# A change to a kernel

A Trainium2 kernel in raw Bass. Each change is traced through the code before it is run; then its result is given, and at the end why.

## The inputs

From the reference program:

~~~python
kernel_name = 'mk_flamingo_gated_d2_seqx_r4_29f782'
~~~

The reference program's inputs, by name, type and shape:

~~~text
x: float32 [8, 256, 256]
ctx_1024: float32 [8, 77, 256]
mask_1x1xSxS2_bk1: bool [1, 1, 256, 77]
g_xattn: float32 [2]
g_ffn: float32 [2]
L0_xattn_Wq: float32 [256, 256]
L0_xattn_bq: float32 [256]
L0_xattn_Wk: float32 [256, 256]
L0_xattn_bk: float32 [256]
L0_xattn_Wv: float32 [256, 256]
L0_xattn_bv: float32 [256]
L0_xattn_Wp: float32 [256, 256]
L0_xattn_bp: float32 [256]
L0_ffn_input_patterns: float32 [2048, 256]
L0_ffn_process_input_weights: float32 [1024, 2048]
L0_ffn_process_values: float32 [1024, 128]
L0_ffn_output_input_weights: float32 [2048, 128]
L0_ffn_output_patterns: float32 [2048, 256]
L1_xattn_Wq: float32 [256, 256]
L1_xattn_bq: float32 [256]
L1_xattn_Wk: float32 [256, 256]
L1_xattn_bk: float32 [256]
L1_xattn_Wv: float32 [256, 256]
L1_xattn_bv: float32 [256]
L1_xattn_Wo: float32 [256, 256]
L1_xattn_bo: float32 [256]
L1_ffn_gate_w: float32 [16, 256]
L1_ffn_Wg: float32 [16, 512, 256]
L1_ffn_Wu: float32 [16, 512, 256]
L1_ffn_Wd: float32 [16, 256, 512]
L1_ffn_Ws_g: float32 [512, 256]
L1_ffn_Ws_u: float32 [512, 256]
L1_ffn_Ws_d: float32 [256, 512]
~~~

## The kernel

This version passes the check below. Parts that the changes do not touch are left out, as marked.

~~~python
from contextlib import ExitStack
import concourse.bass as bass
from concourse import mybir
from concourse.alu_op_type import AluOpType as ALU
ACT = mybir.ActivationFunctionType
AX = mybir.AxisListType.X
F32 = mybir.dt.float32
BF16 = mybir.dt.bfloat16
F32R = mybir.dt.float32r
U16 = mybir.dt.uint16
U8 = mybir.dt.uint8
U32 = mybir.dt.uint32
I32 = mybir.dt.int32
P = 128
B, S, D = 8, 256, 256
T = B * S
DC = D // P
# ... lines 18 to 23 left out
E, F, CAP = 16, 512, 32
FC = F // P
# ... lines 26 to 30 left out
def flamingo_kernel(nc, x_d, ctx_d, gates_d, mask_d, maskT_d, const_d, kone_d,
                    ropeA_d, ropeB_d, attn_d, pat_d, piw_d,
                    pv_d, oiw_d, op_d, gate_d, wg_d, wu_d, wd_d, sg_d, su_d, sd_d, out_d):
    with ExitStack() as ctx:
        def sem(name):
            return ctx.enter_context(nc.semaphore(name))
        starts = {}
        def rounded(name, where, at, cols):
            t = nc.alloc_sbuf_tensor_at(name, [P, cols], F32R, offset=starts[where] + 4 * at)
            return t[:, :]
        def region(name, cols):
            whole = ctx.enter_context(nc.sbuf_tensor(name, [P, cols], F32))
            starts[name] = nc.sbuf_base - 4 * cols
            at = [0]
            def take(n, start=None):
                lo = at[0] if start is None else start
# ... lines 47 to 54 stand in the diff
        qT = xnT_s[:, 0:2 * NG * S].rearrange("p (s g q) -> p s g q", s=2, g=NG)
        qraw = xnT_s[:, 1536:2304].rearrange("p (g q) -> p g q", g=NG)
        qrot = xnT_s[:, 2304:3072].rearrange("p (g q) -> p g q", g=NG)
        pcp = xnT_s[:, 3072:3072 + NP_]
# ... lines 59 to 65 stand in the diff
        pw, digit = cst[:, C_PW:C_DIG], cst[:, C_DIG:C_SEL]
        sel8, iota = cst[:, C_SEL:C_IOTA], cst[:, C_IOTA:C_HM]
        hmask, perm, gates = cst[:, C_HM:C_PERM], cst[:, C_PERM:C_GATE], cst[:, C_GATE:C_END]
        tg = keep(4)
        bn = keep(2 * 6).rearrange("p (t k) -> p t k", k=6)
        mv = keep(2 * 2).rearrange("p (t k) -> p t k", k=2)
        scrap, veps, rstd, mhalf, eps = keep(1), keep(2), keep(2), keep(2), keep(2)
        fbn = keep(2 * 6).rearrange("p (t k) -> p t k", k=6)
        fag = keep(2 * 2).rearrange("p (t k) -> p t k", k=2)
        fmv = keep(T // P * 2).rearrange("p (t k) -> p t k", k=2)
        fveps, frstd = keep(2), keep(T // P)
        ones_b = keep(64).bitcast(BF16)
        tri_b = keep(64).bitcast(BF16)
# ... lines 79 to 84 stand in the diff
        rden, ytmp = tk[:, 0:512], tk[:, 512:1024]
        tied, above, above_lo, eqb = (keep(64).bitcast(BF16) for _ in range(4))
        reached = xnT_s[:, 0:1024].bitcast(BF16).rearrange("p (c n) -> p c n", c=16)
        cntb = keep(4).bitcast(BF16)
        thr, pmax, mx8, mxd, rs8, dsum = (keep(8) for _ in range(6))
        wpad_s = keep(512)
        wpad = wpad_s.rearrange("p (c m) -> p c m", m=32)
        outp = keep(D)
        aggT = keep(8)
        mask_w, maskT_w = keep(2 * 20).bitcast(U32), keep(64).bitcast(U32)
        mask_u, maskT_u = mask_w.bitcast(U8).rearrange("p (t k) -> p t k", t=2), maskT_w.bitcast(U8)
        maskb = keep(80).bitcast(BF16).rearrange("p (t k) -> p t k", t=2)
        maskTb = keep(128).bitcast(BF16)
# ... lines 98 to 104 stand in the diff
        opt = big(16 * D, 0).rearrange("p (c n) -> p c n", c=16)
        kraw = big(NG * KB, 0).rearrange("p (g n) -> p g n", g=NG)
# ... lines 107 to 115 stand in the diff
        PT = vp(H * S, PT_AT).rearrange("p (h q) -> p h q", h=H)
        mpad_s = vp(2 * NG * P)
# ... lines 118 to 124 stand in the diff
        wv = awt[:, 1152:1664].rearrange("p (c m) -> p c m", c=DC)
        wp = awt[:, 1664:2176].rearrange("p (c m) -> p c m", c=DC)
        bv, bp, bq, bk = awt[:, 2176:2432], awt[:, 2432:2688], awt[:, 2688:2691], awt[:, 2691:2694]
        ctxT = att(DC * KB).rearrange("p (c n) -> p c n", c=DC)
        kT = att(NG * KB).rearrange("p (g n) -> p g n", g=NG)
        kbd = att(2 * NG * GH * SK).rearrange("p (s h k) -> p s h k", s=2, k=SK)
        rope = att(2 * S)
        ropeA, ropeB = rope[:, 0:S], rope[:, S:2 * S]
        attnT = att(DC * S).rearrange("p (c q) -> p c q", c=DC)
        kbr = rounded("kbr", "att", PAT_AT, NG * GH * SK).rearrange("p (h k) -> p h k", k=SK)
        pat_s = att(1024 + 368, PAT_AT)
        pat = pat_s[:, 0:1024].rearrange("p (s n) -> p s n", s=2)
        xhi = rounded("xhi", "keep", T // P * D, DC * T).rearrange("p (c t) -> p c t", c=DC)
# ... lines 138 to 149 stand in the diff
        posT = wpad_s[:, 0:256].rearrange("p (t m) -> p t m", t=2)
# ... lines 151 to 167 stand in the diff
        fstat_done, faggr_done, fmv_done, fveps_done, frstd_done = (sem("fstat_done"), sem("faggr_done"), sem("fmv_done"), sem("fveps_done"),
                                                                    sem("frstd_done"))
        stat_done, mv_done, veps_done, rstd_done = sem("stat_done"), sem("mv_done"), sem("veps_done"), sem("rstd_done")
        xn_done, xt_ps, xt_done = sem("xn_done"), sem("xt_ps"), sem("xt_done")
        k_ps, k_raw, k_perm, k_mulA, k_mulB, kT_done = (sem("k_ps"), sem("k_raw"), sem("k_perm"), sem("k_mulA"),
                                                        sem("k_mulB"), sem("kT_done"))
        v_ps, v_done = sem("v_ps"), sem("v_done")
        q_ps, q_raw, q_perm, q_mulA, q_mulB, q_done = (sem("q_ps"), sem("q_raw"), sem("q_perm"), sem("q_mulA"),
                                                       sem("q_mulB"), sem("q_done"))
        qr_done = sem("qr_done")
        kbd_done, rowmax_ps, rowmax_done = sem("kbd_done"), sem("rowmax_ps"), sem("rowmax_done")
        mT_ps, mT_done, score_ps, exp_done, pv_ps = (sem("mT_ps"), sem("mT_done"), sem("score_ps"), sem("exp_done"),
                                                     sem("pv_ps"))
        rden_done, attn_done, proj_ps, bias_done, x_done = (sem("rden_done"), sem("attn_done"), sem("proj_ps"),
                                                            sem("bias_done"), sem("x_done"))
        any_ps, any_done = sem("any_ps"), sem("any_done")
        xlo_done, pat_split = sem("xlo_done"), sem("pat_split")
        phi_done = sem("phi_done")
        ia_ps, ia_done = sem("ia_ps"), [sem(f"ia_done{j}") for j in range(4)]
        tk_step, tk_cnt, tk_tot = sem("tk_step"), sem("tk_cnt"), sem("tk_tot")
        pr_ps, pr_copied, pr_cols, pa_done = sem("pr_ps"), sem("pr_copied"), sem("pr_cols"), sem("pa_done")
        sm_dve, sm_pe, sm_act = sem("sm_dve"), sem("sm_pe"), sem("sm_act")
        agg_ps, agg_done, oa_ps, oa_done = sem("agg_ps"), sem("agg_done"), sem("oa_ps"), sem("oa_done")
        op_ps, op_copied, op_rows, x2_done = sem("op_ps"), sem("op_copied"), sem("op_rows"), sem("x2_done")
        logT_ps, logT_done = sem("logT_ps"), sem("logT_done")
        rt_dve, rt_pe, rt_act = sem("rt_dve"), sem("rt_pe"), sem("rt_act")
        g_done, gw_done, disp_ps, disp_done = sem("g_done"), sem("gw_done"), sem("disp_ps"), sem("disp_done")
        gwt_ps, gwt_done = sem("gwt_ps"), sem("gwt_done")
        gu_ps, gelu_done, h_done, down_ps, down_done = (sem("gu_ps"), sem("gelu_done"), sem("h_done"),
                                                        sem("down_ps"), sem("down_done"))
        comb_ps, y_done = sem("comb_ps"), sem("y_done")
        block = ctx.enter_context(nc.Block())
        def bslice(b):
            return bass.ds(b * S, S)
# ... lines 202 to 217 left out
        def _(sp):
            x_t = x_d.rearrange("(t p) d -> p t d", p=P)
            sp.dma_start(cst[:, 0:C_GATE], const_d).then_inc(const_in, 16)
            sp.dma_start(gates, gates_d).then_inc(const_in, 16)
            sp.dma_start(awt, attn_d[0, :, 0:2694]).then_inc(attn_in, 16)
            sp.dma_start(ctxT, ctx_d).then_inc(attn_in, 16)
            sp.dma_start(x_sb[:, 0:4, :], x_t[:, 0:4, :]).then_inc(x_in, 16)
            for s in range(2):
                sp.dma_start(kbd[GR:P, s, :, :], kone_d).then_inc(kone_in, 16)
            sp.dma_start(x_sb[:, 4:16, :], x_t[:, 4:16, :]).then_inc(x_rest_in, 16)
            sp.dma_start(mask_w, mask_d.rearrange("p t k -> p (t k)")).then_inc(mask_in, 16)
            sp.dma_start(maskT_w, maskT_d).then_inc(mask_in, 16)
            sp.dma_start(ropeA[0:GR, :], ropeA_d).then_inc(mask_in, 16)
            sp.dma_start(ropeB[0:GR, :], ropeB_d).then_inc(mask_in, 16)
            sp.dma_start(piw, piw_d).then_inc(piw_in, 16)
            sp.dma_start(pvt, pv_d).then_inc(piw_in, 16)
            sp.dma_start(oiw, oiw_d).then_inc(piw_in, 16)
            sp.wait_ge(proj_ps, B)
            sp.wait_ge(x_done, B)
            for s in range(2):
                sp.dma_start(pat[:, s], pat_d[s]).then_inc(pat_in[s], 16)
            sp.dma_start(awt, attn_d[1, :, 0:2694]).then_inc(attn_in, 16)
            sp.dma_start(gate, gate_d).then_inc(gate_in, 16)
            with sp.Fori(1, 4) as t:
                for s in range(2):
                    sp.wait_ge(pat_split, t * 2 + (s - 1))
                    sp.dma_start(pat[:, s], pat_d[t * 2 + s]).then_inc(pat_in[s], 16)
# ... lines 245 to 273 stand in the diff
                             x_sb[:, 2 * b:2 * b + 2, :]).then_inc(out_done, 16)
            sp.wait_ge(out_done, 16 * B)
        @block.gpsimd
        def _(pool):
# ... lines 278 to 283 left out
            pool.memset(wpad_s, 0.0).then_inc(cleared, 1)
# ... lines 285 to 309 left out
            def rotary_a(b):
                pool.wait_ge(q_raw, b + 1)
                pool.tensor_tensor(qrot[0:GR], qraw[0:GR], ropeA[0:GR].unsqueeze(1).to_broadcast([GR, NG, S]),
                                   ALU.mult).then_inc(q_mulA, 1)
            pool.wait_ge(cleared, 7)
            for layer in range(2):
# ... lines 316 to 319 left out
                if layer == 1:
                    for j in range(6):
                        g, nh = divmod(j, 2)
                        pool.wait_ge(k_raw, j + 1)
                        pool.tensor_tensor(
                            kT[0:GR, g, 308 * nh:308 * nh + 308].rearrange("p (b k) -> p b k", k=SK),
                            kraw[0:GR, g, 308 * nh:308 * nh + 308].rearrange("p (b k) -> p b k", k=SK),
                            ropeA[0:GR, 0:SK].unsqueeze(1).to_broadcast([GR, 4, SK]), ALU.mult).then_inc(k_mulA, 1)
# ... lines 328 to 344 left out
                    inv_std_second(8 * layer + b, b)
                if layer == 0:
# ... lines 347 to 352 stand in the diff
            act.activation(tg, gates, ACT.Tanh).then_inc(tanh_done, 1)
            def copy_xt(n, out, bank=2):
                act.wait_ge(xt_ps, n + 1)
                act.activation(out, ps[:, bank, :].rearrange("p (c t) -> p c t", c=DC), ACT.Copy
                               ).then_inc(xt_done, 1)
# ... lines 358 to 369 left out
            def round_q(i, s):
                act.wait_ge(q_done, i + 1)
                act.activation(qr[0:GR], qT[0:GR, s], ACT.Copy).then_inc(qr_done, 1)
            for layer in range(2):
# ... lines 374 to 383 left out
                def step(i, b, s, first, last, ahead, layer=layer):
# ... lines 385 to 393 left out
                    for k in range(4):
                        act.wait_ge(score_ps, i * 4 + (k + 1))
                        a = 3 + 2 * (k % 2)
                        act.activation(PT[0:SK, 4 * k:4 * k + 4, :],
                                       ps[0:SK, a:a + 2, :].rearrange("p a (h q) -> p (a h) q", h=2), ACT.Exp
# ... lines 399 to 404 stand in the diff
                with act.Fori(0, B // 2) as t:
                    for j in range(2):
                        b = t * 2 + j
                        copy_xt(b + 8, xhi[:, :, bslice(b)], bank=1 + j)
                with act.Fori(0, 4) as t:
# ... lines 410 to 419 left out
                act.activation(pcp, ps[:, 2:4, :].rearrange("p a n -> p (a n)"), ACT.Copy).then_inc(pr_copied, 1)
# ... lines 421 to 427 left out
                act.activation(outp, ps[:, 5, 0:D], ACT.Copy).then_inc(op_copied, 1)
            def gelu_half(u, f):
# ... lines 430 to 436 stand in the diff
                act.activation(logT, ps[0:E, 7, 0:S], ACT.Copy).then_inc(logT_done, 1)
# ... lines 438 to 445 stand in the diff
                    act.wait_ge(disp_ps, DC * b + c + 1)
                    act.activation(XT[:, :, c, 32 * b:32 * b + 32],
                                   ps[:, lo + c, :].rearrange("p (e s) -> p e s", e=E), ACT.Copy).then_inc(disp_done, 1)
                act.wait_ge(gwt_ps, b + 1)
# ... lines 450 to 471 stand in the diff
            def mm(out, lhsT, rhs, start=True, stop=True):
                return pe.matmul(out, lhsT, rhs, start=start, stop=stop, skip_group_check=True)
            def transpose_xn(n, src, bank=2):
                pe.wait_ge(xn_done, n * 2 + 2)
                for c in range(DC):
                    for t in range(2):
                        at = (c * 2 + t) * P
# ... lines 479 to 498 left out
            for layer in range(2):
# ... lines 500 to 508 left out
                def project_values():
                    for b in range(B):
                        bank = 7 if b % 2 == 0 else 0
# ... lines 512 to 519 left out
                if layer == 1:
# ... lines 521 to 528 left out
                    mm(ps[:, 7, 0:S], ones_b[0:SK, :], seen[0:SK, :]).then_inc(any_ps, 1)
# ... lines 530 to 532 left out
                pe.wait_ge(xt_done, 16 * layer + 1)
# ... lines 534 to 543 left out
                def step(i, b, s, first, last, ahead, layer=layer):
                    n = i + 8 * layer
                    def row_scores(t):
                        for g in range(NG):
                            bank = (3, 4, 5)[g] if t == 0 else (6, 7, 0)[g]
# ... lines 549 to 567 left out
                    for t in range(2):
# ... lines 569 to 572 left out
                        if not last:
                            if t == 0:
                                pe.wait_ge(xt_done, n + 2)
# ... lines 576 to 587 left out
                    def weigh_values(c):
                        bank = 7 if c == 0 else 0
# ... lines 590 to 619 left out
                for b in range(B):
                    pe.wait_ge(xt_done, b + 7)
                    if b >= 2:
                        pe.wait_ge(xlo_done, b - 1)
                    transpose_xn(b + 8, xn[:, b % 2], bank=1 + b % 2)
                pe.wait_ge(xt_done, 2 * B)
                pe.wait_ge(xlo_done, B)
                def four_chunks(t, first):
                    for u in range(4):
                        if u % 2 == 0:
                            pe.wait_ge(pat_split, t * 2 + (u // 2 + 1))
                        at = 256 * (u % 2)
# ... lines 632 to 643 left out
                def top_k(j, chunks):
                    n, base = 8 * chunks, (0, 20, 39)[j]
                    def count(first, more):
                        for half in range(2):
                            pe.wait_ge(tk_cnt, first + half)
# ... lines 649 to 657 left out
                    pe.wait_ge(tk_cnt, base + 18)
                    mm(ps[:, 7, 0:n], ones_b, cntb.unsqueeze(1).to_broadcast([P, chunks, 8]), True, False)
                    pe.wait_ge(tk_cnt, base + 19)
# ... lines 661 to 681 left out
                mm(ps[:, 6, 128:136], onesf[0:8, :], mxd[0:8, :]).then_inc(sm_pe, 1)
                pe.wait_ge(sm_dve, 7)
                mm(ps[:, 6, 136:144], onesf, dsum).then_inc(sm_pe, 1)
# ... lines 685 to 695 left out
                for c in range(16):
                    g = c % 4
                    ins = mm(ps[32 * g:32 * g + 32, 5, 0:D], wpad[:, c, :], opt[:, c, :], c < 4, c >= 12)
                ins.then_inc(op_ps, 1)
                pe.wait_ge(op_copied, 1)
                for b in range(B):
# ... lines 702 to 748 stand in the diff
            shared_half(8)
            shared_half(9)
# ... lines 751 to 757 left out
            for t in range(2):
                ins = pe.transpose(ps[:, 7, P * t:P * t + P], posm[:, P * t:P * t + P], ident)
# ... lines 760 to 766 stand in the diff
                if b == 0:
                    pe.wait_ge(h_done, 2 * B)
                elif b == 1:
                    pe.wait_ge(down_done, B)
                else:
                    pe.wait_ge(disp_done, DC * (b - 1))
# ... lines 773 to 780 left out
                for g in range(4):
                    for t in range(2):
                        at = S * (g % 2) + P * t
                        ins = pe.transpose(ps[:, lo + 2 + g // 2, at:at + P], GW[b % 2][:, t, P * g:P * g + P], ident)
                ins.then_inc(gwt_ps, 1)
            pe.wait_ge(disp_done, DC * B)
            pe.wait_ge(gwt_done, B)
            def four_experts(t, first):
# ... lines 789 to 807 stand in the diff
            for b in range(B):
                if b >= 2:
# ... lines 810 to 816 left out
        def _(dve):
# ... lines 818 to 828 left out
            def normalise(i, b, out):
                dve.wait_ge(rstd_done, i + 1)
                for t in range(2):
                    dve.tensor_scalar(out[:, t, :], x_sb[:, b * 2 + t, :], mv[:, t, 0:1], rstd[:, t:t + 1],
                                      ALU.subtract, ALU.mult).then_inc(xn_done, 1)
# ... lines 834 to 844 left out
            def normalise_second(i, b, out):
                dve.wait_ge(frstd_done, i + 1)
# ... lines 847 to 852 stand in the diff
                                  ps[:, 1, :].rearrange("p (t d) -> p t d", t=2),
                                  bp.unsqueeze(1).to_broadcast([P, 2, D]), ALU.add).then_inc(bias_done, 1)
# ... lines 855 to 859 left out
            def rotary_b(i, b, s):
                dve.wait_ge(q_perm, b + 1)
                dve.tensor_tensor(qT[0:GR, s], ps_all[0:GR, 1:3, :].rearrange("p a n -> p (a n)")[:, 0:NG * S]
                                  .rearrange("p (g q) -> p g q", g=NG),
                                  ropeB[0:GR].unsqueeze(1).to_broadcast([GR, NG, S]), ALU.mult).then_inc(q_mulB, 1)
# ... lines 865 to 867 left out
            for layer in range(2):
# ... lines 869 to 871 left out
                if layer == 0:
                    dve.tensor_scalar(bqs[0:GR], bq[0:GR], -0.25, None, ALU.mult).then_inc(bqs_done, 1)
# ... lines 874 to 885 left out
                if layer == 0:
                    dve.wait_ge(x_rest_in, 16)
                    dve.wait_ge(mask_in, 64)
                    dve.tensor_scalar(maskb[:, :, 0:SK], mask_u[:, :, 0:SK], MASKED, None, ALU.mult).then_inc(prepared, 1)
                    dve.tensor_scalar(maskTb, maskT_u, MASKED, None, ALU.mult).then_inc(prepared, 1)
                    dve.tensor_scalar(seen, maskT_u, -1.0, 1.0, ALU.mult, ALU.add).then_inc(prepared, 1)
# ... lines 892 to 907 left out
                def step(i, b, s, first, last, ahead, layer=layer):
# ... lines 909 to 924 left out
                        normalise(i + 2, b + 2, xn[:, s])
                    if not first:
# ... lines 927 to 932 stand in the diff
                        dve.wait_ge(pv_ps, i * 2 + (c + 1))
                        dve.reciprocal(rd, ps[:, bank, S:2 * S]).then_inc(rden_done, 1)
                        if layer == 0:
                            dve.wait_ge(rden_done, i * 2 + (c + 1))
                        else:
                            dve.wait_ge(rden_done, b * 4 + (2 * B + 2 * c + 1))
                            dve.tensor_tensor(rd, rd, anyv, ALU.mult).then_inc(rden_done, 1)
                            dve.wait_ge(rden_done, b * 4 + (2 * B + 2 * c + 2))
                        dve.tensor_tensor(attnT[:, c, :], ps[:, bank, 0:S], rd, ALU.mult).then_inc(attn_done, 1)
                    if last:
                        add_projection(i, b, layer)
                steps(dve, layer, step)
                dve.wait_ge(x_done, B * (layer + 1))
# ... lines 946 to 961 stand in the diff
                        dve.wait_ge(ia_ps, t * 16 + (8 * s - 8))
                    dve.tensor_copy(phi[:, s], pat[:, s]).then_inc(phi_done, 1)
                    dve.wait_ge(phi_done, t * 2 + (s + 1))
                    dve.tensor_tensor(plo[:, s], pat[:, s], phi[:, s], ALU.subtract).then_inc(pat_split, 1)
# ... lines 966 to 975 left out
                def top_k(j, data, chunks, k, out):
# ... lines 977 to 994 left out
                    def search(keys, tot0):
# ... lines 996 to 998 left out
                        for it in range(DIGITS):
                            dve.scalar_tensor_tensor(out=chunked(level), in0=digit.unsqueeze(2).to_broadcast([P, RADIX, 8]),
                                                     scalar=float(RADIX ** (DIGITS - 1 - it)),
                                                     in1=thr.unsqueeze(1).to_broadcast([P, RADIX, 8]),
                                                     op0=ALU.mult, op1=ALU.add).then_inc(tk_step, 1)
# ... lines 1004 to 1011 left out
                            dve.scalar_tensor_tensor(out=met, in0=ps[:, 7, 0:P], scalar=float(k), in1=level,
                                                     op0=ALU.is_ge, op1=ALU.mult).then_inc(tk_step, 1)
# ... lines 1014 to 1028 left out
                    dve.tensor_tensor(eq_, eq_, tied_, ALU.mult).then_inc(tk_cnt, 1)
# ... lines 1030 to 1038 left out
                dve.tensor_tensor(wpad[:, :, 0:8], acts.rearrange(chunk8, b=8), selm.rearrange(chunk8, b=8),
                                  ALU.mult).then_inc(tk_cnt, 1)
# ... lines 1041 to 1047 left out
                dve.tensor_scalar(mxd[0:8, :], ident[0:8, 0:8], mx8[0:8, 0:1], None, ALU.mult).then_inc(sm_dve, 1)
# ... lines 1049 to 1052 left out
                dve.tensor_tensor(g64, acts[:, 0:64].rearrange(chunk8, b=8), rs8.unsqueeze(1).to_broadcast([P, 8, 8]),
                                  ALU.subtract).then_inc(sm_dve, 1)
                dve.wait_ge(sm_act, 1)
                dve.tensor_tensor(s64, g64, s64, ALU.mult).then_inc(sm_dve, 1)
# ... lines 1057 to 1062 left out
                dve.tensor_tensor(s64, s64, rs8.unsqueeze(1).to_broadcast([P, 8, 8]), ALU.mult).then_inc(sm_dve, 1)
# ... lines 1064 to 1067 left out
                dve.tensor_tensor(wpad[:, :, 0:8], acts.rearrange(chunk8, b=8), selm.rearrange(chunk8, b=8),
                                  ALU.mult).then_inc(tk_cnt, 1)
                for b in range(B):
                    dve.wait_ge(op_rows, b + 1)
                    xt = x_sb[:, 2 * b:2 * b + 2, :]
                    dve.scalar_tensor_tensor(out=xt, in0=ps[:, 1 + b % 2, 0:D].unsqueeze(1).to_broadcast([P, 2, D]),
                                             scalar=tg[:, 2:3], in1=xt, op0=ALU.mult, op1=ALU.add
# ... lines 1075 to 1084 stand in the diff
                dve.scalar_tensor_tensor(out=xt, in0=ps[:, 4 + u % 2, :].rearrange("p (t d) -> p t d", t=2),
# ... lines 1086 to 1096 stand in the diff
                ins.then_inc(rt_dve, 1)
                dve.wait_ge(rt_dve, count[0])
            logits = ps[:, 7, 256:512].rearrange("p (t e) -> p t e", e=E)
            pr3 = probs.rearrange("p (t e) -> p t e", e=E)
# ... lines 1101 to 1123 left out
            route(dve.tensor_tensor_scan(cum, probs, work, 0.0, ALU.mult, ALU.add))
            route(dve.tensor_tensor(posm, cum, work, ALU.mult))
            shared_half(12)
            dve.wait_ge(rt_pe, 3)
# ... lines 1128 to 1134 stand in the diff
                    if b >= 2:
                        dve.wait_ge(disp_ps, DC * (b - 1))
                        dve.wait_ge(gw_done, 2 * (b - 1))
                    dve.tensor_tensor(G[s][:, t].rearrange("p (e s) -> p e s", e=E),
                                      iota.unsqueeze(1).to_broadcast([P, E, 32]),
                                      posT[:, t, E * b:E * b + E].unsqueeze(2).to_broadcast([P, E, 32]), ALU.is_equal
                                      ).then_inc(g_done, 1)
                for t in range(2):
                    dve.wait_ge(g_done, 2 * b + t + 1)
                    if b >= 2:
                        dve.wait_ge(gwt_ps, b - 1)
                    dve.tensor_tensor(GW[s][:, t].rearrange("p (e s) -> p e s", e=E),
# ... lines 1147 to 1156 stand in the diff
                dve.scalar_tensor_tensor(out=xt, in0=ps[:, 6 + b % 2, :].rearrange("p (t d) -> p t d", t=2),
                                         scalar=tg[:, 3:4], in1=xt, op0=ALU.mult, op1=ALU.add).then_inc(y_done, 1)
# ... lines 1159 to 1237 left out
~~~

## The check

Each version is built for the chip and then run in the instruction-level simulator with its race detector on. The run must end, and the outputs must be finite and agree with the reference within bounds. A version can fail by a data race, a semaphore race, a deadlock, NaN or inf, wrong values, a read of memory that it has not written, or a refusal by the build. The simulator fills memory that was never written with NaN and refuses most reads of bytes that still belong to an earlier tile. The race detector takes semaphore waits and drains, with what follows from them, as order. Queue order serves between TensorE's matmuls and transposes, except in the row-tile case below; on another engine it does not order a compute instruction's write after an earlier compute instruction's read, whatever the distance. It also counts as data races, when nothing orders them, two engines on one PSUM bank and 32-partition quadrant, reads included; two matmuls from different row tiles of one tiling mode into one bank and quadrant; and two Pool instructions in which different Q7 cores both read or both write the same 16 partitions, the cores being counted from each operand's start partition. A wait on an engine's compute instruction covers its earlier compute instructions. Most reads of SBUF or PSUM bytes last written under another tensor's name are refused, padding included.

## Change 1, to the kernel above

~~~diff
--- before.py
+++ after.py
@@ -47,8 +47,11 @@
                 at[0] = lo + n
                 assert at[0] <= cols, (name, at[0], cols)
                 return whole[:, lo:lo + n]
-            return take
-        keep = region("keep", 13900)
+            def used(multiple):
+                at[0] = -(-at[0] // multiple) * multiple
+                return at[0]
+            return take, used
+        keep, keep_used = region("keep", 13904)
         x_sb = keep(T // P * D).rearrange("p (t d) -> p t d", d=D)
         xnT_s = keep(DC * T)
         xnT = xnT_s.rearrange("p (c t) -> p c t", c=DC)
@@ -59,7 +62,8 @@
         qr = rounded("qr", "keep", T // P * D + 3072, NG * S).rearrange("p (g q) -> p g q", g=NG)
         xn_s = keep(2 * 2 * D)
         xn = xn_s.rearrange("p (s t d) -> p s t d", s=2, d=D)
-        xnT_b = keep(DC * S).rearrange("p (c t) -> p c t", c=DC)
+        xnT_b_s = keep(DC * S)
+        xnT_b = xnT_b_s.rearrange("p (c t) -> p c t", c=DC)
         cst = keep(C_END)
         ident, onesf = cst[:, C_ID:C_ONE], cst[:, C_ONE:C_TRI]
         par = cst[:, C_PAR:C_PW].rearrange("p (a m) -> p a m", a=2)
@@ -79,6 +83,7 @@
         ident_b = keep(64).bitcast(BF16)
         bqs = keep(NG)
         acts = keep(128)
+        TK_AT = keep_used(8)
         tk = keep(8 * 128)
         key, flip, met, gtm, selm = (tk[:, 128 * j:128 * j + 128] for j in range(5))
         khi, klo, level = (tk[:, 640 + 64 * j:704 + 64 * j].bitcast(U16) for j in range(3))
@@ -98,7 +103,7 @@
         seen = keep(128).bitcast(BF16)
         anyv = keep(S)
         gate = keep(DC * E).rearrange("p (c e) -> p c e", c=DC)
-        big = region("big", 19456)
+        big, _ = region("big", 19456)
         piw = big(16 * NP_).rearrange("p (c n) -> p c n", c=16)
         pvt = big(8 * DV).rearrange("p (c n) -> p c n", c=8)
         oiw = big(NO)
@@ -107,9 +112,7 @@
         XT = big(E * DC * S, 2048).rearrange("p (e c t) -> p e c t", e=E, c=DC)
         EO = big(4 * B * D, 0).rearrange("p (g b d) -> p g b d", g=4, b=B)
         xn_all = big(T // P * D, 10240).rearrange("p (t d) -> p t d", d=D)
-        sw = big(3072)
-        hT = big(2 * FC * S).rearrange("p (s f n) -> p s f n", s=2, f=FC)
-        vp = region("vp", 8192)
+        vp, _ = region("vp", 8192)
         V = vp(B * D).rearrange("p (b d) -> p b d", b=B)
         Vpad = vp(2 * H * 32).rearrange("p (s h m) -> p s h m", s=2, h=H)
         PT_AT = B * D + 2 * H * 32
@@ -118,7 +121,7 @@
         mpad = mpad_s.rearrange("p (t g m) -> p t g m", t=2, g=NG)
         GWT = vp(B * 4 * S, 0).rearrange("p (b g t) -> p b g t", b=B, g=4)
         PAT_AT = 9576
-        att = region("att", PAT_AT + 1392)
+        att, _ = region("att", PAT_AT + 1392)
         awt = att(2176 + 518)
         wq = awt[:, 0:576].rearrange("p (c g m) -> p c g m", c=DC, g=NG)
         wk = awt[:, 576:1152].rearrange("p (c g m) -> p c g m", c=DC, g=NG)
@@ -138,12 +141,25 @@
         xlo = rounded("xlo", "vp", PT_AT, DC * T).rearrange("p (c t) -> p c t", c=DC)
         phi = rounded("phi", "att", 3928, 1024).rearrange("p (s n) -> p s n", s=2)
         plo = rounded("plo", "keep", T // P * D + DC * T, 1024).rearrange("p (s n) -> p s n", s=2)
-        ew = att(2 * 3072, 0)
-        hgl = att(2 * 512).rearrange("p (f n) -> p f n", f=2)
-        eo_s = att(2 * 2 * D)
-        eo = eo_s.rearrange("p (s t d) -> p s t d", s=2, d=D)
-        GW = [att(1024).rearrange("p (t n) -> p t n", t=2) for _ in range(2)]
-        G = [a.rearrange("p (t n) -> p t n", t=2) for a in (xn_s, eo_s)]
+        WCOLS = 2 * DC * F + FC * D
+        raw = [att(WCOLS, 2 * WCOLS), big(WCOLS, 16384)]
+        hgl = att(1024).rearrange("p (f n) -> p f n", f=2)
+        hval = att(512)
+        whi = [rounded("whi0", "att", 0, WCOLS), rounded("whi1", "big", 10240, WCOLS),
+               rounded("swhi", "big", 0, WCOLS)]
+        wlo = [rounded("wlo0", "att", WCOLS, WCOLS), rounded("wlo1", "big", 10240 + WCOLS, WCOLS),
+               rounded("swlo", "big", WCOLS, WCOLS)]
+        SHARED = 2
+        KEEP_X, KEEP_XN = T // P * D, T // P * D + DC * T
+        hhi_s, hlo_s = rounded("hhi_s", "big", 6144, 2048), rounded("hlo_s", "big", 8192, 2048)
+        hhi_e, hlo_e = rounded("hhi_e", "keep", KEEP_X, 2048), rounded("hlo_e", "keep", KEEP_X + 2048, 2048)
+        thi = [rounded("thi0", "keep", KEEP_XN, 512), rounded("thi1", "keep", TK_AT, 512)]
+        tlo = [rounded("tlo0", "keep", KEEP_XN + 512, 512), rounded("tlo1", "keep", TK_AT + 512, 512)]
+        ghi = ctx.enter_context(nc.sbuf_tensor("ghi", [P, DC * E], F32R))[:, :]
+        glo = ctx.enter_context(nc.sbuf_tensor("glo", [P, DC * E], F32R))[:, :]
+        eo = [a.rearrange("p (t d) -> p t d", t=2) for a in (xnT_b_s, wpad_s)]
+        G = [a.rearrange("p (t n) -> p t n", t=2) for a in (xn_s, xnT_s[:, 0:1024])]
+        GW = [xnT_s[:, 1024 * j:1024 * j + 1024].rearrange("p (t n) -> p t n", t=2) for j in (1, 2)]
         logT = anyv[0:E, :]
         probs, sc2_s, work, posm = (tk[:, 256 * j:256 * j + 256] for j in range(4))
         sc2 = sc2_s.rearrange("p (t m) -> p t m", t=2)
@@ -151,17 +167,16 @@
         cum = wpad_s[:, 256:512]
         ps = ctx.enter_context(nc.psum_tensor("ps", [P, 8, 512], F32))
         ps_all = ps[:, :, :]
-        def weights(base):
-            return (base[:, 0:1024].rearrange("p (c f) -> p c f", c=DC),
-                    base[:, 1024:2048].rearrange("p (c f) -> p c f", c=DC),
-                    base[:, 2048:3072].rearrange("p (f d) -> p f d", f=FC))
-        expert_w = [weights(ew[:, 3072 * s:3072 * s + 3072]) for s in range(2)]
-        shared_w = weights(sw)
+        PIECES = [bass.ds(1024 * j, 1024) for j in range(3)]
         x_rest_in = sem("x_rest_in")
         x_in, const_in, attn_in, mask_in = sem("x_in"), sem("const_in"), sem("attn_in"), sem("mask_in")
         kone_in, pat_in = sem("kone_in"), [sem("pat_in0"), sem("pat_in1")]
         piw_in, op_in, gate_in, sw_in = sem("piw_in"), sem("op_in"), sem("gate_in"), sem("sw_in")
-        egu_in, ed_in = [sem("egu_in0"), sem("egu_in1")], [sem("ed_in0"), sem("ed_in1")]
+        ew_in = [sem("ew_in0"), sem("ew_in1")]
+        gu_hi, d_hi, t_hi = sem("gu_hi"), sem("d_hi"), sem("t_hi")
+        gu_split, d_split, t_split = sem("gu_split"), sem("d_split"), sem("t_split")
+        sw_hi, sw_split, gate_hi, gate_split = sem("sw_hi"), sem("sw_split"), sem("gate_hi"), sem("gate_split")
+        hval_done, hhi_done = sem("hval_done"), sem("hhi_done")
         eo_moved = [sem("eo_moved0"), sem("eo_moved1")]
         out_done = sem("out_done")
         cleared, prepared, tanh_done, bqs_done = sem("cleared"), sem("prepared"), sem("tanh_done"), sem("bqs_done")
@@ -245,29 +260,32 @@
             sp.wait_ge(pr_ps, 1)
             sp.dma_start(opt, op_d).then_inc(op_in, 16)
             sp.wait_ge(oa_ps, 1)
-            for w, d in zip(shared_w, (sg_d, su_d, sd_d)):
-                sp.dma_start(w, d).then_inc(sw_in, 16)
+            for piece, d in zip(PIECES, (sg_d, su_d, sd_d)):
+                sp.dma_start(raw[1][:, piece], d).then_inc(sw_in, 16)
+            def load_expert(x, slot):
+                for piece, d in zip(PIECES, (wg_d, wu_d, wd_d)):
+                    sp.dma_start(raw[slot][:, piece], d[x]).then_inc(ew_in[slot], 16)
             sp.wait_ge(x_done, 2 * B)
-            for e in range(2):
-                for w, d, arrived in zip(expert_w[e], (wg_d, wu_d, wd_d), (egu_in, egu_in, ed_in)):
-                    sp.dma_start(w, d[e]).then_inc(arrived[e], 16)
+            load_expert(0, 0)
+            sp.wait_ge(sw_split, 3)
+            load_expert(1, 1)
+            sp.wait_ge(gu_split, 2)
+            sp.wait_ge(d_split, 1)
+            load_expert(2, 0)
             def expert_traffic(t, q, load):
-                s = q % 2
                 if load:
-                    sp.wait_ge(gu_ps, t * 8 + 2 * (B + q + 1))
-                    for w, d in zip(expert_w[s][0:2], (wg_d, wu_d)):
-                        sp.dma_start(w, d[t * 4 + (q + 2)]).then_inc(egu_in[s], 16)
-                    sp.wait_ge(down_ps, t * 4 + (B + q + 1))
-                    sp.dma_start(expert_w[s][2], wd_d[t * 4 + (q + 2)]).then_inc(ed_in[s], 16)
+                    sp.wait_ge(gu_split, t * 8 + (2 * q + 4))
+                    sp.wait_ge(d_split, t * 4 + (q + 2))
+                    load_expert(t * 4 + (q + 3), (q + 1) % 2)
                 sp.wait_ge(down_done, t * 4 + (B + q + 1))
                 for g in range(4):
-                    sp.dma_start(EO[32 * q:32 * q + 32, t, g::4, :], eo[32 * g:32 * g + 32, s, :, :]
-                                 ).then_inc(eo_moved[s], 16)
+                    sp.dma_start(EO[32 * q:32 * q + 32, t, g::4, :], eo[q % 2][32 * g:32 * g + 32]
+                                 ).then_inc(eo_moved[q % 2], 16)
             with sp.Fori(0, 3) as t:
                 for q in range(4):
                     expert_traffic(t, q, True)
             for q in range(4):
-                expert_traffic(3, q, q < 2)
+                expert_traffic(3, q, q == 0)
             for b in range(B):
                 sp.wait_ge(y_done, b + 1)
                 sp.dma_start(out_d.rearrange("(t p) d -> p t d", p=P)[:, 2 * b:2 * b + 2, :],
@@ -347,6 +365,18 @@
                     pool.wait_ge(ia_ps, 64)
                     pool.memset(PT[64:P].rearrange("p h q -> p (h q)"), 0.0).then_inc(cleared, 1)
                     pool.wait_ge(cleared, 8)
+            def low_parts(t, q):
+                x, slot = t * 4 + q, q % 2
+                pool.wait_ge(d_hi, x + 1)
+                pool.tensor_tensor(wlo[slot][:, PIECES[2]], raw[slot][:, PIECES[2]], whi[slot][:, PIECES[2]],
+                                   ALU.subtract).then_inc(d_split, 1)
+                pool.wait_ge(t_hi, x + 1)
+                pool.tensor_tensor(tlo[slot], XT[:, x:x + 1, :, :].rearrange("p o c t -> p (o c t)")
+                                   if isinstance(x, int) else XT[:, bass.ds(x, 1), :, :].rearrange("p o c t -> p (o c t)"),
+                                   thi[slot], ALU.subtract).then_inc(t_split, 1)
+            with pool.Fori(0, E // 4) as t:
+                for q in range(4):
+                    low_parts(t, q)
         @block.scalar
         def _(act):
             act.wait_ge(const_in, 32)
@@ -399,6 +429,12 @@
                                        ).then_inc(exp_done, 1)
                     if not last:
                         round_q(i + 1, 1 - s)
+                    elif layer == 1:
+                        act.wait_ge(gate_in, 16)
+                        act.activation(ghi, gate.rearrange("p c e -> p (c e)"), ACT.Copy).then_inc(gate_hi, 1)
+                        act.wait_ge(sw_in, 48)
+                        for piece in PIECES:
+                            act.activation(whi[SHARED][:, piece], raw[1][:, piece], ACT.Copy).then_inc(sw_hi, 1)
                 steps(act, layer, step)
                 if layer == 1:
                     break
@@ -430,7 +466,7 @@
                 act.wait_ge(gu_ps, u * 2 + (f + 1))
                 act.activation(hgl[:, f, :], ps[:, 2 * f, :], ACT.Gelu).then_inc(gelu_done, 1)
             for b in range(B):
-                copy_xt(24 + b, xnT[:, :, bslice(b)], bank=6)
+                copy_xt(24 + b, xhi[:, :, bslice(b)], bank=6)
                 if b > 0:
                     gelu_half((b - 1) // 2, (b - 1) % 2)
                 act.wait_ge(logT_ps, b + 1)
@@ -438,8 +474,18 @@
             gelu_half(3, 1)
             act.wait_ge(rt_dve, 2)
             act.activation(probs, probs, ACT.Exp).then_inc(rt_act, 1)
+            def round_weights(slot, piece):
+                act.activation(whi[slot][:, PIECES[piece]], raw[slot][:, PIECES[piece]], ACT.Copy
+                               ).then_inc(d_hi if piece == 2 else gu_hi, 1)
+            def round_tokens(x, slot):
+                act.activation(thi[slot], XT[:, bass.ds(x, 1), :, :].rearrange("p o c t -> p (o c t)"), ACT.Copy
+                               ).then_inc(t_hi, 1)
             for h in range(8, 16):
                 gelu_half(h // 2, h % 2)
+                if h == 10:
+                    act.wait_ge(ew_in[0], 48)
+                if h in (10, 12, 14):
+                    round_weights(0, (h - 10) // 2)
             for b in range(B):
                 lo = 4 * (b % 2)
                 for c in range(DC):
@@ -450,22 +496,35 @@
                 act.activation(GWT[:, b].rearrange("p g t -> p (g t)"),
                                ps[:, lo + 2:lo + 4, :].rearrange("p a n -> p (a n)"), ACT.Copy
                                ).then_inc(gwt_done, 1)
+            act.wait_ge(disp_done, DC * B)
+            round_tokens(0, 0)
             def expert_out(u, s, reused):
                 act.wait_ge(down_ps, u + 1)
                 if reused is not None:
                     act.wait_ge(eo_moved[s], reused)
-                act.activation(eo[:, s], ps[:, 4 + s, :].rearrange("p (t d) -> p t d", t=2), ACT.Copy
+                act.activation(eo[s], ps[:, 4 + s, :].rearrange("p (t d) -> p t d", t=2), ACT.Copy
                                ).then_inc(down_done, 1)
-            def four_experts(t, first):
+            def four_experts(t, first, last):
                 for q in range(4):
                     u = t * 4 + (B + q)
+                    slot = (q + 1) % 2
+                    more = not (last and q == 3)
+                    if more:
+                        act.wait_ge(ew_in[slot], t * 96 + 48 * ((q + 1) // 2 + 1))
+                        round_weights(slot, 0)
                     gelu_half(u, 0)
-                    gelu_half(u, 1)
+                    if more:
+                        round_weights(slot, 1)
                     if not (first and q == 0):
                         expert_out(u - 1, (q - 1) % 2, None if first and q < 3 else t * 128 + 64 * ((q - 1) // 2))
-            four_experts(0, True)
-            with act.Fori(1, E // 4) as t:
-                four_experts(t, False)
+                    if more:
+                        round_weights(slot, 2)
+                        round_tokens(t * 4 + (q + 1), slot)
+                    gelu_half(u, 1)
+            four_experts(0, True, False)
+            with act.Fori(1, E // 4 - 1) as t:
+                four_experts(t, False, False)
+            four_experts(E // 4 - 1, False, True)
             expert_out(B + E - 1, 1, 64 * (E // 2 - 1))
         @block.tensor
         def _(pe):
@@ -702,47 +761,60 @@
                     if b >= 2:
                         pe.wait_ge(x2_done, b - 1)
                     mm(ps[:, 1 + b % 2, 0:D], sel8[:, b:b + 1].to_broadcast([P, P]), outp).then_inc(op_rows, 1)
-            def gate_up(u, f, w, rhs, first=False):
+            def split_products(out, w, x, first, last):
+                for j, (lhsT, rhs) in enumerate(((w[0], x[0]), (w[0], x[1]), (w[1], x[0]))):
+                    ins = mm(out, lhsT, rhs, first and j == 0, last and j == 2)
+                return ins
+            def gate_up(u, f, slot, tokens, first=False):
                 if not first:
                     pe.wait_ge(h_done, u * 2 + (f - 1))
-                for bank, m in ((2 * f, w[0]), (2 * f + 1, w[1])):
+                for m in range(2):
                     for a in range(2):
-                        at = P * (2 * f + a)
                         for c in range(DC):
-                            ins = mm(ps[:, bank, S * a:S * a + S], m[:, c, at:at + P], rhs(c), c == 0, c == DC - 1)
+                            at = 1024 * m + F * c + P * (2 * f + a)
+                            ins = split_products(ps[:, 2 * f + m, S * a:S * a + S],
+                                                 (whi[slot][:, at:at + P], wlo[slot][:, at:at + P]), tokens(c),
+                                                 c == 0, c == DC - 1)
                 ins.then_inc(gu_ps, 1)
-            def down(u, s, w, first=False):
+            def down(u, s, slot, h, first=False):
                 pe.wait_ge(h_done, u * 2 + 2)
                 if not first:
                     pe.wait_ge(down_done, u)
                 for t in range(2):
                     for f in range(FC):
-                        ins = mm(ps[:, 4 + s, D * t:D * t + D], hT[:, s, f, P * t:P * t + P], w[2][:, f, :],
-                                 f == 0, f == FC - 1)
+                        at, row = 2048 + D * f, 1024 * s + S * f + P * t
+                        ins = split_products(ps[:, 4 + s, D * t:D * t + D],
+                                             (h[0][:, row:row + P], h[1][:, row:row + P]),
+                                             (whi[slot][:, at:at + D], wlo[slot][:, at:at + D]), f == 0, f == FC - 1)
                 ins.then_inc(down_ps, 1)
             def shared_half(h):
                 u, f = h // 2, h % 2
-                gate_up(u, f, shared_w, lambda c: xnT[:, c, S * u:S * u + S], u == 0)
+                gate_up(u, f, SHARED, lambda c: (xhi[:, c, S * u:S * u + S], xlo[:, c, S * u:S * u + S]), u == 0)
                 if f == 0 and u > 0:
-                    down(u - 1, (u - 1) % 2, shared_w, u == 1)
+                    down(u - 1, (u - 1) % 2, SHARED, (hhi_s, hlo_s), u == 1)
             def logits_to_rows(b):
                 pe.wait_ge(logT_done, b + 1)
                 for t in range(2):
                     at = 256 + E * (2 * b + t)
                     ins = pe.transpose(ps[:, 7, at:at + E], logT[:, P * t:P * t + P], ident[0:E, 0:E])
                 return ins
-            pe.wait_ge(gate_in, 16)
+            pe.wait_ge(gate_split, 1)
             pe.wait_ge(x_done, 2 * B)
             for b in range(B):
+                if b > 0:
+                    pe.wait_ge(xlo_done, B + b)
                 transpose_xn(24 + b, xn_all[:, 2 * b:2 * b + 2, :], bank=6)
                 if b == 1:
-                    pe.wait_ge(sw_in, 48)
+                    pe.wait_ge(sw_split, 3)
                 if b > 0:
                     shared_half(b - 1)
                     logits_to_rows(b - 1)
                 pe.wait_ge(xt_done, 24 + b + 1)
+                pe.wait_ge(xlo_done, B + b + 1)
                 for c in range(DC):
-                    ins = mm(ps[0:E, 7, 0:S], gate[:, c, :], xnT[:, c, S * b:S * b + S], c == 0, c == DC - 1)
+                    ins = split_products(ps[0:E, 7, 0:S], (ghi[:, E * c:E * c + E], glo[:, E * c:E * c + E]),
+                                         (xhi[:, c, S * b:S * b + S], xlo[:, c, S * b:S * b + S]),
+                                         c == 0, c == DC - 1)
                 ins.then_inc(logT_ps, 1)
             shared_half(7)
             logits_to_rows(B - 1).then_inc(rt_pe, 1)
@@ -760,7 +832,7 @@
             ins.then_inc(rt_pe, 1)
             for h in range(13, 16):
                 shared_half(h)
-            down(B - 1, 1, shared_w)
+            down(B - 1, 1, SHARED, (hhi_s, hlo_s))
             for b in range(B):
                 lo = 4 * (b % 2)
                 pe.wait_ge(g_done, 2 * b + 2)
@@ -789,19 +861,20 @@
                 for q in range(4):
                     s = q % 2
                     u = t * 4 + (B + q)
-                    pe.wait_ge(egu_in[s], t * 64 + 32 * (q // 2 + 1))
-                    def rhs(c, q=q):
-                        return XT[:, t * 4 + q, c, :]
-                    gate_up(u, 0, expert_w[s], rhs)
+                    pe.wait_ge(gu_split, t * 8 + (2 * q + 2))
+                    pe.wait_ge(t_split, t * 4 + (q + 1))
+                    def tokens(c, s=s):
+                        return thi[s][:, S * c:S * c + S], tlo[s][:, S * c:S * c + S]
+                    gate_up(u, 0, s, tokens)
                     if not (first and q == 0):
-                        pe.wait_ge(ed_in[1 - s], t * 32 + 16 * ((q - 1) // 2 + 1))
-                        down(u - 1, 1 - s, expert_w[1 - s])
-                    gate_up(u, 1, expert_w[s], rhs)
+                        pe.wait_ge(d_split, t * 4 + q)
+                        down(u - 1, 1 - s, 1 - s, (hhi_e, hlo_e))
+                    gate_up(u, 1, s, tokens)
             four_experts(0, True)
             with pe.Fori(1, E // 4) as t:
                 four_experts(t, False)
-            pe.wait_ge(ed_in[1], 16 * E // 2)
-            down(B + E - 1, 1, expert_w[1])
+            pe.wait_ge(d_split, E)
+            down(B + E - 1, 1, 1, (hhi_e, hlo_e))
             for s in range(2):
                 pe.wait_ge(eo_moved[s], 64 * E // 2)
             pe.wait_ge(down_done, B + E)
@@ -847,6 +920,10 @@
                 for t in range(2):
                     dve.tensor_scalar(out[:, t, :], x_sb[:, 2 * b + t, :], fmv[:, 2 * b + t, 0:1],
                                       frstd[:, 2 * b + t:2 * b + t + 1], ALU.subtract, ALU.mult).then_inc(xn_done, 1)
+            def low_part(n, b, bank):
+                dve.wait_ge(xt_done, n + 1)
+                dve.tensor_tensor(xlo[:, :, S * b:S * b + S], ps[:, bank, :].rearrange("p (c t) -> p c t", c=DC),
+                                  xhi[:, :, S * b:S * b + S], ALU.subtract).then_inc(xlo_done, 1)
             def add_projection(i, b, layer):
                 dve.wait_ge(proj_ps, i + 1)
                 dve.tensor_tensor(ytmp.rearrange("p (t d) -> p t d", t=2),
@@ -927,6 +1004,10 @@
                         stats_second(i - 1, b - 1)
                     if layer == 1 and not last:
                         rotary_b(i + 1, b + 1, 1 - s)
+                    if last and layer == 1:
+                        dve.wait_ge(gate_hi, 1)
+                        dve.tensor_tensor(glo, gate.rearrange("p c e -> p (c e)"), ghi, ALU.subtract
+                                          ).then_inc(gate_split, 1)
                     for c in range(DC):
                         bank = 7 if c == 0 else 0
                         rd = rden[:, S * c:S * c + S]
@@ -946,16 +1027,12 @@
                 stats_second(8 * layer + B - 1, B - 1)
                 if layer == 1:
                     break
-                def low_part(b):
-                    dve.wait_ge(xt_done, b + 9)
-                    dve.tensor_tensor(xlo[:, :, S * b:S * b + S], ps[:, 1 + b % 2, :].rearrange("p (c t) -> p c t", c=DC),
-                                      xhi[:, :, S * b:S * b + S], ALU.subtract).then_inc(xlo_done, 1)
                 for b in range(B):
                     dve.wait_ge(xt_ps, b + 7)
                     normalise_second(b, b, xn[:, b % 2])
                     if b > 0:
-                        low_part(b - 1)
-                low_part(B - 1)
+                        low_part(8 + b - 1, b - 1, 1 + (b - 1) % 2)
+                low_part(8 + B - 1, B - 1, 1 + (B - 1) % 2)
                 def split_patterns(t, s, free):
                     dve.wait_ge(pat_in[s], t * 16 + 16)
                     if not free:
@@ -1075,10 +1152,22 @@
                                              ).then_inc(x2_done, 1)
             for b in range(B):
                 normalise_second(8 + b, b, xn_all[:, 2 * b:2 * b + 2, :])
-            def gated(u, s, f):
+                if b < 3:
+                    dve.wait_ge(sw_hi, b + 1)
+                    dve.tensor_tensor(wlo[SHARED][:, PIECES[b]], raw[1][:, PIECES[b]], whi[SHARED][:, PIECES[b]],
+                                      ALU.subtract).then_inc(sw_split, 1)
+                if b > 0:
+                    low_part(24 + b - 1, b - 1, 6)
+            def gated(u, s, f, h, after):
+                at = 1024 * s + 512 * f
                 dve.wait_ge(gelu_done, u * 2 + (f + 1))
-                dve.tensor_tensor(hT[:, s, 2 * f:2 * f + 2, :].rearrange("p f n -> p (f n)"), hgl[:, f, :],
-                                  ps[:, 2 * f + 1, :], ALU.mult).then_inc(h_done, 1)
+                if after:
+                    dve.wait_ge(h_done, u * 2 + f)
+                dve.tensor_tensor(hval, hgl[:, f, :], ps[:, 2 * f + 1, :], ALU.mult).then_inc(hval_done, 1)
+                dve.wait_ge(hval_done, u * 2 + (f + 1))
+                dve.tensor_copy(h[0][:, at:at + 512], hval).then_inc(hhi_done, 1)
+                dve.wait_ge(hhi_done, u * 2 + (f + 1))
+                dve.tensor_tensor(h[1][:, at:at + 512], hval, h[0][:, at:at + 512], ALU.subtract).then_inc(h_done, 1)
             def add_shared(u):
                 dve.wait_ge(down_ps, u + 1)
                 xt = x_sb[:, 2 * u:2 * u + 2, :]
@@ -1086,11 +1175,17 @@
                                          scalar=tg[:, 3:4], in1=xt, op0=ALU.mult, op1=ALU.add
                                          ).then_inc(down_done, 1)
             def shared_half(h):
-                gated(h // 2, h // 2 % 2, h % 2)
+                gated(h // 2, h // 2 % 2, h % 2, (hhi_s, hlo_s), h > 0)
                 if h % 2 == 0 and h > 0:
                     add_shared(h // 2 - 1)
+            def low_weights(x, slot, piece):
+                dve.wait_ge(gu_hi, x * 2 + (piece + 1))
+                dve.tensor_tensor(wlo[slot][:, PIECES[piece]], raw[slot][:, PIECES[piece]],
+                                  whi[slot][:, PIECES[piece]], ALU.subtract).then_inc(gu_split, 1)
             for h in range(8):
                 shared_half(h)
+                if h == 0:
+                    low_part(24 + B - 1, B - 1, 6)
             count = [0]
             def route(ins):
                 count[0] += 1
@@ -1128,7 +1223,10 @@
             route(dve.tensor_copy(posT, ps[:, 7, 0:S].rearrange("p (t m) -> p t m", t=2)))
             for h in range(13, 16):
                 shared_half(h)
+                if h < 15:
+                    low_weights(0, 0, h - 13)
             add_shared(B - 1)
+            dve.wait_ge(gu_ps, 2 * B)
             for b in range(B):
                 s = b % 2
                 for t in range(2):
@@ -1147,10 +1245,15 @@
                                       G[s][:, t].rearrange("p (e s) -> p e s", e=E),
                                       sc2[:, t, E * b:E * b + E].unsqueeze(2).to_broadcast([P, E, 32]), ALU.mult
                                       ).then_inc(gw_done, 1)
-            with dve.Fori(0, E // 2) as t:
+            def two_experts(t, last):
                 for s in range(2):
                     for f in range(2):
-                        gated(t * 2 + (B + s), s, f)
+                        if not (last and s == 1):
+                            low_weights(t * 2 + (s + 1), 1 - s, f)
+                        gated(t * 2 + (B + s), s, f, (hhi_e, hlo_e), True)
+            with dve.Fori(0, E // 2 - 1) as t:
+                two_experts(t, False)
+            two_experts(E // 2 - 1, True)
             for b in range(B):
                 dve.wait_ge(comb_ps, b + 1)
                 xt = x_sb[:, 2 * b:2 * b + 2, :]
~~~

### Trace

1. Diff in order.
 - `region` gains `used`; `keep` grows 13900 to 13904 columns. `xnT_b_s` is named, and `TK_AT` is aligned to 8.
 - `sw` and `hT` leave `big`. `raw`, `whi`, `wlo`, `hhi`/`hlo`, `thi`/`tlo`, `ghi`/`glo` and `hval` arrive; `eo`, `G`, `GW` move.
 - `egu_in`/`ed_in` become `ew_in`, `gu_hi`, `d_hi`, `t_hi` and the `*_split` semaphores.
 - SP loads raw weights and paces on `gu_split`/`d_split`. Pool gains `low_parts`.
 - ScalarE rounds gate, shared and expert weights and tokens; `copy_xt(24 + b, xhi...)`.
 - TensorE uses three-term products, waits on `xlo_done` per `b`, and on `sw_split`.
 - VectorE gains `low_part` inside the layer-1 normalise loop, shared `wlo`, a three-instruction `gated`, `low_weights`, and `two_experts`.

2. Space. Regions: 13904 + 19456 + 8192 + 10968 = 52520 columns, 210080 bytes; `ghi` and `glo` add 128 each, giving 210336. The Trainium skill gives about 208 KiB usable. The printed sum fits with about 2,500 bytes over; unprinted allocations cannot be added. 13904 * 4 = 55616 is a multiple of 32.

3. Overlays in `big`. `swhi` 0-3072, `swlo` 3072-6144, `hhi_s` 6144-8192, `hlo_s` 8192-10240, `whi1`/`wlo1` 10240-16384, `raw[1]` 16384-19456. `xn_all` is 10240-14336, so `whi1` overlies it. Does ScalarE write `whi1` before `xn_all` is read? `round_weights(1, 0)` is in the expert loop, after ScalarE's `gwt_ps` waits, and TensorE transposed `xn_all` earlier in its queue; ordered. `XT` (2048-10240) overlies the shared weights and `hhi_s`. It is written after `disp_ps`, which TensorE raises after `down(B - 1, 1, SHARED, ...)`; ordered. `EO` row `t` overlies `XT` experts 4(t-1) to 4t-1, already split by then.

4. Overlays in `keep`. `G[1]` and `GW` cover `xhi`; `dve.wait_ge(gu_ps, 2 * B)` puts them after the last shared `xhi` read. `hhi_e`/`hlo_e` cover `G[1]`/`GW` and are written after `gelu_done` 17, thus after `gu_ps` 17 behind all dispatch matmuls. `thi0` covers `G[0]` and is written after `gwt_ps` 8. The readers' names agree with the last writers in each case.

5. Shared weights. SP loads `raw[1]` after `oa_ps` 1; where `oa_ps` is raised is in left-out lines. ScalarE in the last layer-1 step waits `sw_in` 48 and raises `sw_hi` to 3. VectorE raises `sw_split` at `b` = 0, 1, 2, and TensorE waits for 3 at `b == 1`. VectorE reaches `b` = 2 after `low_part(25, 1, 6)`? At `b = 2` the order printed is normalise, then `sw_hi` 3 and the subtract, then `low_part(24 + 1, 1, 6)`. Before that, of the `xt_done` counts `b = 1` needs 25 only, from TensorE's `b = 0`. So `sw_split` 3 does not depend on TensorE passing its wait; that closes.

6. PSUM bank 6 between ScalarE and VectorE. `low_part` waits `xt_done` n + 1, so ScalarE's read is complete, and TensorE's next transpose waits `xlo_done` B + b. No two engines meet in the bank.

7. Does the new `low_part` inside VectorE's normalise loop hold it up against TensorE? VectorE's order is: for `b` 0..7, `normalise_second(8 + b, ...)`, perhaps a `wlo`, then `low_part(24 + b - 1, b - 1, 6)`. Only after the loop comes `for h in range(8): shared_half(h)`, whose `gated` is the only raiser of `h_done`. `low_part(n, ...)` begins with `dve.wait_ge(xt_done, n + 1)`.

8. TensorE by hand.
 - `b = 0`: transpose 24, wait `xt_done` 25 and `xlo_done` 9, logits.
 - `b = 1`: `xlo_done` 9, transpose 25, `sw_split` 3, `shared_half(0)`: `first` is `u == 0`, no `h_done` wait. Then `xt_done` 26, `xlo_done` 10, which VectorE raises at its `b = 2`.
 - `b = 2`: transpose 26, `shared_half(1)`: u = 0, f = 1, `first` again true, no wait. Then `xlo_done` 11, from VectorE's `b = 3`.
 - `b = 3`: transpose 27, then `shared_half(2)`: u = 1, f = 0, `first` false. `gate_up` runs `pe.wait_ge(h_done, u * 2 + (f - 1))`, that is `h_done >= 1`.

9. VectorE at that moment. Its `b = 4` trip does `low_part(27, 3, 6)`, needing `xt_done` 28; transpose 27 was issued ahead of the wait, so ScalarE's `copy_xt(27, ...)` supplies 28. Its `b = 5` trip does `low_part(28, 4, 6)`, needing `xt_done` 29. That count comes from `copy_xt(28, ...)`, which waits `xt_ps` 29, raised by `transpose_xn(28, ...)` in TensorE's `b = 4` trip, behind its blocked `shared_half(2)`.

10. Can another line lift `h_done` to 1? `h_done` appears in `then_inc` only in the last subtract of `gated`. The first call is `shared_half(0)` on VectorE, after the loop over `b` has reached 7. Can `xt_done` reach 29 otherwise? Only `copy_xt` raises it, and layers 0 and 1 use indices 0..23 before these (`copy_xt(24 + b, ...)` continues the count). ScalarE copies index 28 only with `xt_ps` 29. So TensorE waits for VectorE's `gated`, and VectorE waits for TensorE's transpose 28: a closed cycle. The old loop had no wait on `xt_done` here, so VectorE reached `shared_half(0)` regardless.

11. Remaining places. Pool's `low_parts` waits `d_hi` and `t_hi`, starting only in the expert phase. SP's slot pacing matches: `load_expert(2, 0)` after `gu_split` 2 and `d_split` 1; q = 0, t = 0 loads expert 3 into slot 1 after `gu_split` 4 and `d_split` 2, expert 1's totals. None of this is reached before step 10's cycle.

12. Operands. Rounded tiles are written in F32R by ScalarE, VectorE and Pool, each in SBUF; Pool touches no PSUM. No refusal is seen. No race or unwritten read is found ahead of the cycle, and it holds on every schedule because each link is a semaphore wait in a fixed queue. The forecast is a hang, with TensorE stuck at `h_done >= 1` and VectorE at `xt_done >= 29`.

Verdict before the run: it deadlocks (chance of passing: 3 in 100).

### Result

The version deadlocked.

~~~text
DeadlockException: Deadlock detected!
simulate(): machine quiescent with 64 timeline(s) still parked — deadlock:
  core 0 I-133: parked on SemWait { wait: SyncWait { sync_type: semaphore, id: 117, ant_name: Some("gu_split"), wait_mode: sem_ge_imm, wait_value: Some(2), wait_reg: None }, receive_overhead_ns: 0 }
  core 0 I-1697: parked on SemWait { wait: SyncWait { sync_type: semaphore, id: 212, ant_name: Some("gu_ps"), wait_mode: sem_ge_imm, wait_value: Some(3), wait_reg: None }, receive_overhead_ns: 8 }
[cut]
~~~

## Trying a fix

Steps 7 to 10 found this. The printed `gu_ps` 3 is ScalarE's `gelu_half(1, 0)`, awaiting TensorE's blocked `shared_half(2)`; `gu_split` 2 is SP, downstream. The cut hides TensorE and VectorE. VectorE must interleave `low_part` with `shared_half` in TensorE's order.

~~~diff
--- before.py
+++ after.py
@@ -1157,6 +1157,4 @@
                     dve.tensor_tensor(wlo[SHARED][:, PIECES[b]], raw[1][:, PIECES[b]], whi[SHARED][:, PIECES[b]],
                                       ALU.subtract).then_inc(sw_split, 1)
-                if b > 0:
-                    low_part(24 + b - 1, b - 1, 6)
             def gated(u, s, f, h, after):
                 at = 1024 * s + 512 * f
@@ -1183,8 +1181,9 @@
                 dve.tensor_tensor(wlo[slot][:, PIECES[piece]], raw[slot][:, PIECES[piece]],
                                   whi[slot][:, PIECES[piece]], ALU.subtract).then_inc(gu_split, 1)
+            low_part(24, 0, 6)
             for h in range(8):
+                if h < B - 1:
+                    low_part(25 + h, h + 1, 6)
                 shared_half(h)
-                if h == 0:
-                    low_part(24 + B - 1, B - 1, 6)
             count = [0]
             def route(ins):
~~~

`low_part(25 + h, ...)` needs only the transpose that TensorE issues before `shared_half(h)`, and every `h_done` wait of TensorE is met by an earlier VectorE half. Normalising no longer waits on `xt_done`; the counts of `xlo_done` and `h_done` stay the same. The routing, dispatch and expert phases now run for the first time, with many overlays partly resting on left-out lines, so a second fault there is the main risk. Chance of passing: 77 in 100.

The patched version passed the check.

The run confirms that interleaving `low_part` with `shared_half` cures the deadlock, and that the outputs, with the routing, dispatch and expert phases run, agree with the reference within bounds in the simulator; the patched version was not run on a chip. No wait was added. What is given up is an overlap: `low_part(24, 0, 6)`, and with it the logits of batch 0, now comes after all eight normalisations. Neither hunk was tested alone.

## Why change 1 failed

The deciding rule comes from the code: each engine's queue is fixed, so `wait_ge` calls that close a cycle hang on every schedule. Before the change VectorE's loop over `b` held no wait on `xt_done`, so it reached `shared_half(0)`, the first call that raises `h_done`, without waiting for any of the transposes 24 to 31.

A chip would hang too: the Trainium skill's hang page names unsatisfiable semaphore waits as a cause (not run).

The trace in hindsight. Steps 7 to 10 decided it and recount correctly. Step 11 is false in "starting only in the expert phase": ScalarE raises `d_hi` through `round_weights(0, 2)` at `h` = 14, still in the shared phase, so Pool's first subtract may run there; the finding is untouched. Its "None of this is reached before step 10's cycle" is false too: the sync queue had reached, but not passed, the `gu_split` 2 wait that the step lists. Step 5 left the raise of `oa_ps` to left-out lines; that parked wait shows that the waits on `oa_ps` and on `sw_split` 3 were passed. Step 2: the build succeeded, so space is settled. Step 10's count of indices 0 to 23 rests partly on left-out lines; the patched version, which keeps those counts, ran to the end.

To carry over. When a per-batch step that waits on another engine is added to a loop, run both queues forward together and check that no later trip needs an instruction which the other engine issues only after a result this engine produces beyond the loop.
